# A change to a kernel

A Trainium2 kernel in Tile. Each change is traced through the code before it is run; then its result is given, and at the end why.

## The inputs

The reference program's inputs, by name, type and shape:

~~~text
x: float32 [6250, 128]
src: int32 [100000]
dst: int32 [100000]
edge_attr_16: float32 [100000, 16]
edge_type_8: int32 [100000]
edge_weight1: float32 [100000, 1]
L0_gnn_W_l: float32 [128, 128]
L0_gnn_b_l: float32 [128]
L0_gnn_W_r: float32 [128, 128]
L1_gnn_weight: float32 [8, 128, 128]
L1_gnn_bias: float32 [128]
L2_gnn_W: float32 [5, 256, 256]
L2_gnn_w_ih: float32 [768, 256]
L2_gnn_w_hh: float32 [768, 256]
L2_gnn_b_ih: float32 [768]
L2_gnn_b_hh: float32 [768]
L2_gnn_l0_w: float32 [256, 384]
L2_gnn_l0_b: float32 [256]
L2_gnn_l1_w: float32 [128, 256]
L2_gnn_l1_b: float32 [128]
L3_gnn_eW1: float32 [272, 128]
L3_gnn_eb1: float32 [128]
L3_gnn_eW2: float32 [128, 128]
L3_gnn_eb2: float32 [128]
L3_gnn_nW1: float32 [256, 128]
L3_gnn_nb1: float32 [128]
L3_gnn_nW2: float32 [128, 128]
L3_gnn_nb2: float32 [128]
~~~

## The kernel

This version passes the check below. Parts that the changes do not touch are left out, as marked.

~~~python
from contextlib import ExitStack
import concourse.bass as bass
import concourse.tile as tile
from concourse import mybir
from concourse.masks import make_identity
from concourse._compat import with_exitstack
F32 = mybir.dt.float32
BF16 = mybir.dt.bfloat16
I32 = mybir.dt.int32
AF = mybir.ActivationFunctionType
ALU = mybir.AluOpType
AX = mybir.AxisListType
P = 128
N, E, D = 6250, 100000, 128
NT = (N + P - 1) // P
NPAD = NT * P
EP, EC = 125, E // 125
EH = EC // 2
G = 2
GS = G * P
NG = E // GS + NT
W = NG * G
# ... lines 23 to 28 left out
RCH = 40
U = 12
US = 256
SU = 11
DW = 512
SLOTS = 18
NU = (N + U - 1) // U
NUR = 528
KH = (NT + 1) // 2
SLACK = 768
NK = (E + P - 1) // P
NKP = 7 * P
WB = 56
# ... lines 42 to 51 left out
def place(tc, sort, rows, ps, ident, ones, key_i, keep, last_i, k):
    nc = tc.nc
    jp = sort.tile([P, P], F32, name=f"jp{k}")
    nc.gpsimd.iota(jp, pattern=[[1, P]], base=0, channel_multiplier=-1, allow_small_or_imprecise_dtypes=True)
    before = sort.tile([P, P], F32, name=f"before{k}")
    nc.vector.tensor_scalar(before, jp, 0.0, None, op0=ALU.is_gt)
# ... lines 58 to 63 left out
    nc.gpsimd.iota(iota_g, pattern=[[1, NG]], base=0, channel_multiplier=0, allow_small_or_imprecise_dtypes=True)
    iota_p = sort.tile([P, 1], F32, name=f"iota_p{k}")
    nc.gpsimd.iota(iota_p, pattern=[[0, 1]], base=0, channel_multiplier=1, allow_small_or_imprecise_dtypes=True)
    def one_of(b, name):
        oh = sort.tile([EP, EC], BF16, tag="oh", bufs=3, name=name)
        nc.vector.tensor_scalar(oh, binf, float(b), None, op0=ALU.is_equal)
# ... lines 70 to 97 left out
    base = sort.tile([NT, 1], F32, tag="base", name=f"base{k}")
    nc.vector.tensor_copy(base, p_b[:NT, :1])
    base_s = sort.tile([NT, 1], F32, tag="base_s", name=f"base_s{k}")
    nc.vector.tensor_scalar(base_s, base, float(GS), None, op0=ALU.mult)
    pre = sort.tile([NT, EC], F32, tag="pre", name=f"pre{k}")
    nc.vector.scalar_tensor_tensor(pre, cur, base_s, cnt, op0=ALU.add, op1=ALU.subtract)
    first = sort.tile([NT, NG], F32, tag="first", name=f"first{k}")
    nc.vector.tensor_scalar(first, iota_g, base, None, op0=ALU.is_equal)
# ... lines 106 to 114 left out
    l0 = sort.tile([P, NT], F32, tag="l0", name=f"l0{k}")
    nc.vector.tensor_scalar(l0, p_l[:, :NT], 1.0, float(P), op0=ALU.subtract, op1=ALU.mult)
    nc.vector.tensor_scalar(last_i, l0, iota_p, None, op0=ALU.add)
# ... lines 118 to 137 left out
    nc.vector.scalar_tensor_tensor(row, p_i, float(W), t_i, op0=ALU.mult, op1=ALU.add)
    return row
@with_exitstack
def general(ctx: ExitStack, tc: tile.TileContext, a, out):
# ... lines 142 to 144 left out
    dram = ctx.enter_context(tc.tile_pool(name="dram", bufs=1, space=bass.MemoryType.DRAM))
# ... lines 146 to 150 left out
    nc.gpsimd.iota(iota_n, pattern=[[1, P]], base=0, channel_multiplier=0,
                   allow_small_or_imprecise_dtypes=True)
    iota_p = const.tile([P, 1], F32, name="iota_p")
    nc.gpsimd.iota(iota_p, pattern=[[0, 1]], base=0, channel_multiplier=1,
                   allow_small_or_imprecise_dtypes=True)
# ... lines 156 to 164 left out
    with tc.tile_pool(name="sort", bufs=1) as sort:
# ... lines 166 to 176 left out
        FB = 110
# ... lines 178 to 180 left out
        for w0 in range(0, W, FB):
            w1 = min(w0 + FB, W)
# ... lines 183 to 187 left out
        def scatter(rec, j, table, row, c, group):
            st = nc.gpsimd.indirect_dma_start(
                out=table, out_offset=bass.IndirectOffsetOnAxis(ap=row[:, c:c + 1], axis=0),
                in_=rec[:, j, :], in_offset=None)
            tc.declare_no_dep(st.ins, group=group, reason="rows of other edges")
            tc.add_to_no_dep_group(group, st.ins)
# ... lines 194 to 202 left out
        CB = 50
        attr = a["edge_attr_16"].rearrange("(p c) k -> p c k", p=EP)
        for c0 in range(0, EC, CB):
            at = sort.tile([EP, CB, 16], F32, tag="at", bufs=2, name=f"at{c0}")
# ... lines 207 to 304 left out
    with tc.tile_pool(name="l0", bufs=1) as l0:
# ... lines 306 to 351 left out
    with tc.tile_pool(name="l1", bufs=1) as l1:
# ... lines 353 to 380 left out
    with tc.tile_pool(name="l2", bufs=1) as l2:
# ... lines 382 to 393 left out
        w0 = load_w(l2, "l0_wT", 3, 256)
        b0 = load_c(l2, "l0_b", 2)
        w1 = load_w(l2, "l1_wT", 2, D)
        b1 = row_of("L2_gnn_l1_b", D)
        hT = l2.tile([P, 2, NPAD], F32, name="hT")
        wT_v = a["WT"].rearrange("l (k p) n -> l p k n", p=P)
        for layer in range(LAYERS):
            wT = l2.tile([P, 2, 256], F32, tag="wT", name=f"wT{layer}")
            nc.sync.dma_start(wT, wT_v[layer])
            wf = l2.tile([P, 2, 6 * D], F32, tag="wf", bufs=2, name=f"wf{layer}")
# ... lines 404 to 415 left out
            for t0, t1 in chunks:
                n = (t1 - t0) * P
                cs = slice(t0 * P, t1 * P)
                nm = f"{layer}_{t0}"
# ... lines 420 to 424 left out
                aT = l2.tile([P, 2, 512], F32, tag="aT", bufs=2, name=f"aT{nm}")
# ... lines 426 to 430 left out
                hold = [xT[:, cs]] if layer == 0 else [hT[:, 0, cs], hT[:, 1, cs]]
                new = []
# ... lines 433 to 481 left out
            y0 = l2.tile([P, 2, 512], F32, tag="aT", bufs=2, name=f"y0_{t0}")
# ... lines 483 to 498 left out
    with tc.tile_pool(name="l3", bufs=1) as l3:
# ... lines 500 to 522 left out
        for c0 in range(0, NG, RCH):
            c1 = min(c0 + RCH, NG)
# ... lines 525 to 530 left out
            for g in range(c0, c1):
# ... lines 532 to 534 left out
                aT = l3.tile([G * R2, P], F32, tag="aT3", bufs=3, name=f"aT3_{g}")
# ... lines 536 to 557 left out
        for t0, t1 in chunks:
# ... lines 559 to 564 left out
            aT = l3.tile([P, 512], F32, tag="aTn", bufs=2, name=f"aTn{t0}")
            nc.vector.tensor_copy(aT[:, :n], p[:, :n])
            p = ps(f"u_p{t0}")
            nc.tensor.matmul(p[:, :n], n1[:, 0, :], xT[:, t0 * P:t1 * P], start=True, stop=False)
            nc.tensor.matmul(p[:, :n], n1[:, 1, :], aT[:, :n], start=False, stop=True)
# ... lines 570 to 585 left out
def even(ctx: ExitStack, tc: tile.TileContext, a, out, rec_d, start_d, list_d, rc):
    nc = tc.nc
    const = ctx.enter_context(tc.tile_pool(name="fconst", bufs=1))
    dram = ctx.enter_context(tc.tile_pool(name="fdram", bufs=1, space=bass.MemoryType.DRAM))
# ... lines 590 to 593 left out
    nc.gpsimd.iota(iota_n, pattern=[[1, P]], base=0, channel_multiplier=0,
# ... lines 595 to 597 left out
    rec3_d = dram.tile([P * W3 + P * NK - E, R3], F32, name="rec3_d")
# ... lines 599 to 603 left out
    x1_d = dram.tile([NPAD, D], F32, name="x1_d")
    x2_d = dram.tile([NPAD, D], F32, name="x2_d")
    xT_d = dram.tile([P, NPAD], F32, name="xT_d")
    tab = [dram.tile([NPAD, 2 * D], F32, name="tab0")]
# ... lines 608 to 615 stand in the diff
    listed = [t for ts in sparse for t in ts]
    src_l = const.tile([P, len(listed), SLOTS], I32, name="src_l")
    loc_l = const.tile([P, len(listed), SLOTS], F32, name="loc_l")
    hots = [(i, j) for i in range(len(listed)) for j in range(SLOTS)]
    def split(pool, parts, v, shape, name, tag="rest"):
# ... lines 621 to 623 left out
        nc.scalar.copy(hi, v)
        nc.vector.tensor_tensor(r, v, hi, op=ALU.subtract)
        nc.scalar.copy(mid, r)
        nc.vector.tensor_tensor(lo, r, mid, op=ALU.subtract)
    def halve(parts, v):
        hi, lo = parts
        nc.scalar.copy(hi, v)
        nc.vector.tensor_tensor(lo, v, hi.bitcast(F32), op=ALU.subtract)
    def play(*events):
        for _, f in sorted((e for es in events for e in es), key=lambda e: e[0]):
# ... lines 634 to 654 left out
    def gather(dst, table, idx):
        nc.gpsimd.indirect_dma_start(out=dst, out_offset=None, in_=table,
                                     in_offset=bass.IndirectOffsetOnAxis(ap=idx, axis=0))
    def layer_norm(ys, dsts, nm):
# ... lines 659 to 664 left out
        v = work.tile([P, LNB], F32, tag="var", name=f"fvar{nm}")
        nc.vector.tensor_scalar(v[:, :m], mv[:, :m, 1], EPS, None, op0=ALU.add)
        r = work.tile([P, LNB], F32, tag="sq", name=f"fsd{nm}")
        nc.scalar.activation(r[:, :m], v[:, :m], AF.Sqrt)
        rs = work.tile([P, LNB], F32, tag="rs", name=f"frs{nm}")
        nc.vector.reciprocal(rs[:, :m], r[:, :m])
        for j, (y, d) in enumerate(zip(ys, dsts)):
# ... lines 672 to 675 left out
    with tc.tile_pool(name="f0", bufs=1) as l0, \
            tc.tile_pool(name="f0p", bufs=1, space=bass.MemoryType.PSUM) as psum:
# ... lines 678 to 691 left out
        for t0, t1 in chunks:
            xin = l0.tile([P, 4, D], F32, tag="xr", bufs=3, name=f"xin{t0}")
# ... lines 694 to 702 left out
        dst_l = l0.tile([P, len(listed), SLOTS], I32, name="dst_l")
        for i, ts in enumerate(sparse):
            _, at = nc.values_load_multi_w_load_instructions(
                start[0:1, NUR + 4 * i:NUR + 4 * i + len(ts)], engines=[ET.SP], min_val=0, max_val=E,
# ... lines 707 to 718 stand in the diff
        nc.gpsimd.iota(iota_k, pattern=[[1, KH * 2 * U]], base=0, channel_multiplier=0,
                       allow_small_or_imprecise_dtypes=True)
# ... lines 721 to 728 stand in the diff
                return
            d, b, n = blocks[i]
            recs[b] = rec = l0.tile([P, SU, 2, 2], F32, tag="recs", bufs=4, name=f"recs{b}")
            _, at = nc.values_load_multi_w_load_instructions(
                start[0:1, b:b + n], engines=[ET.SP], min_val=0, max_val=E,
                skip_runtime_bounds_check_because="counts of edges, none above their number")
            for u in range(n):
                nc.sync.dma_start(rec[:, u, :, :].rearrange("p j r -> p (j r)"),
                                  rec_d[bass.ds(at[u], US), :].rearrange("(p j) r -> p (j r)", p=P))
        def block_keys(i):
            if i >= len(blocks):
                return
            d, b, n = blocks[i]
            rec = recs.pop(b)
            keys[b] = key = l0.tile([P, SU, 2], F32, tag="key", bufs=3, name=f"key{b}")
            nc.vector.scalar_tensor_tensor(key[:, :n, :], rec[:, :n, :, 0], float(-1024 * b),
                                           iota_u[:, :n].unsqueeze(2).to_broadcast([P, n, 2]),
                                           op0=ALU.add, op1=ALU.subtract)
            ohss[b] = ohs = l0.tile([P, 2 * SU, P], BF16, tag="ohs", bufs=2, name=f"ohs{b}")
# ... lines 748 to 750 left out
        def hot_keys(b, u):
            ks = []
            for j in range(2):
                ohk = l0.tile([P, 2 * KH * U], BF16, tag="ohk", bufs=6, name=f"ohk{b}_{u}_{j}")
                nc.vector.tensor_scalar(ohk, iota_k, keys[b][:, u, j:j + 1], None, op0=ALU.is_equal)
                ks.append(ohk)
            hot[b, u] = ks
        def subtile(d, b, u, after):
            if after:
                hot_keys(*after)
# ... lines 761 to 775 stand in the diff
            if d >= len(dense):
                return
            parts[d, g] = xs = l0.tile([P, XG, 3, D], BF16, tag="xs", bufs=3, name=f"xs{d}_{g}")
            nc.sync.dma_start(xs.rearrange("p n q d -> p n (q d)"),
                              x_in[XG * g * P:XG * (g + 1) * P, :].rearrange("(n p) d -> p n d", p=P))
        def dense0(d, s):
# ... lines 782 to 784 left out
            for q in range(3):
                nc.tensor.matmul(sums["d", d], parts[d, g][:, s % XG, q, :], stages[d][:, s, :],
# ... lines 787 to 790 left out
            if s == NT - 1:
                aggT[dense[d]] = aT = l0.tile([P, DW], F32, tag="aT0", bufs=2, name=f"aT0_{d}")
                nc.scalar.copy(aT, sums.pop(("d", d)))
                del stages[d]
        def fetch0(k):
            if k >= len(hots):
                return
            i, j = hots[k]
            msgs[k] = msg = l0.tile([P, 3 * D], BF16, tag="msg", bufs=14, name=f"m0_{k}")
            gather(msg, x_in, src_l[:, i, j:j + 1])
        def hot0(k):
            if k >= len(hots):
                return
            i, j = hots[k]
            hot[k] = s = l0.tile([P, P], BF16, tag="S", bufs=8, name=f"s0_{k}")
            nc.vector.tensor_scalar(s, iota_h, loc_l[:, i, j:j + 1], None, op0=ALU.is_equal)
        def sparse0(k):
            i, j = hots[k]
# ... lines 809 to 813 left out
            nc.tensor.matmul(p[:, :3 * D], hot.pop(k), msgs.pop(k), start=(j == 0), stop=(j == SLOTS - 1))
            if j == SLOTS - 1:
                sums["t", listed[i]] = ag = l0.tile([P, D], F32, tag="ag0", bufs=4, name=f"ag0_{i}")
                nc.vector.tensor_reduce(ag, p[:, :3 * D].rearrange("p (q d) -> p d q", q=3), AX.X, ALU.add)
                del sums["s", i]
# ... lines 819 to 825 stand in the diff
            nc.scalar.copy(aggT[ts][:, j * P:(j + 1) * P], p[:, :P])
        def post(ts, at, by):
            m, n, r0 = len(ts), len(ts) * P, ts[0] * P
            h = {}
            ev = []
            def rows(d, w=D):
                return d[r0:r0 + n, :].rearrange("(n p) d -> p n d", p=P)
            def load():
                h["xr"] = xr = l0.tile([P, 4, D], F32, tag="xr", bufs=3, name=f"xr{r0}")
                if ts[-1] == NT - 1:
                    nc.vector.memset(xr[:, m - 1, :], 0.0)
                    nc.sync.dma_start(xr[:last, m - 1, :], a["x"][(NT - 1) * P:N, :])
                else:
                    nc.sync.dma_start(xr[:, :m, :], rows(a["x"]))
            def turn(key, name):
                p = ps(f"{name}_p{r0}")
                for j in range(m):
                    nc.tensor.transpose(p[:, j * P:(j + 1) * P], h[key][:, j, :], ident)
                h[name] = xT = l0.tile([P, DW], F32, tag=name, bufs=2, name=f"{name}{r0}")
                nc.scalar.copy(xT[:, :n], p[:, :n])
            def out1():
                aT = aggT.pop(ts)
                p = ps(f"ol_p{r0}")
                for j in range(m):
                    nc.tensor.matmul(p[:, j * D:(j + 1) * D], aT[:, j * P:(j + 1) * P], w_l[:, 0, :], start=True, stop=True)
                h["o"] = o = l0.tile([P, 4, D], F32, tag="o", bufs=2, name=f"fo{r0}")
                for j in range(m):
                    nc.vector.scalar_tensor_tensor(o[:, j, :], p[:, j * D:(j + 1) * D], rc[:, ts[j]:ts[j] + 1], b_l,
                                                   op0=ALU.mult, op1=ALU.add)
            def out2():
                o = h["o"]
                p = ps(f"or_p{r0}")
# ... lines 858 to 861 left out
                sq = l0.tile([P, 4, D], F32, tag="x0", bufs=2, name=f"fsq{r0}")
                nc.scalar.activation(sq[:, :m, :], o[:, :m, :], AF.Square)
                h["x"] = sq
            def norm():
                sq = h["x"]
                ss = l0.tile([P, 4], F32, tag="ss", bufs=2, name=f"fss{r0}")
                nc.vector.tensor_reduce(ss[:, :m], sq[:, :m, :], AX.X, ALU.add)
                nc.vector.tensor_scalar(ss[:, :m], ss[:, :m], 1e-24, None, op0=ALU.max)
                nrm = l0.tile([P, 4], F32, tag="nrm", bufs=2, name=f"fnrm{r0}")
                nc.scalar.activation(nrm[:, :m], ss[:, :m], AF.Sqrt)
                h["nrm"] = nrm
            def normed():
                o = h["o"]
                rn = l0.tile([P, 4], F32, tag="rn", bufs=2, name=f"frn{r0}")
                nc.vector.reciprocal(rn[:, :m], h["nrm"][:, :m])
                for j in range(m):
                    nc.vector.scalar_tensor_tensor(o[:, j, :], o[:, j, :], rn[:, j:j + 1], h["xr"][:, j, :],
                                                   op0=ALU.mult, op1=ALU.add)
                x = h["x"]
                layer_norm([o[:, j, :] for j in range(m)], [x[:, j, :] for j in range(m)], f"a{r0}")
                nc.sync.dma_start(rows(x1_d), x[:, :m, :])
            def product(j, i):
                ht = l0.tile([P, 512], F32, tag="ht", bufs=3, name=f"fht{r0}_{j}_{i}")
                p = ps(f"fhw_p{r0}_{j}_{i}")
                nc.tensor.matmul(p, h["xT1"][:, j * P:(j + 1) * P], wr_f[:, i * 512:(i + 1) * 512], start=True, stop=True)
                nc.scalar.copy(ht, p)
                t = ts[j]
                nc.sync.dma_start(hw_v[t * P:(t + 1) * P, 4 * i:4 * i + 4], ht.rearrange("p (r d) -> p r d", d=D))
            seq = [load, lambda: turn("xr", "xT0"), out1, out2, norm, normed, None, None, lambda: turn("x", "xT1"), None]
            for j in range(m):
                for i in range(2):
                    seq.append(lambda j=j, i=i: product(j, i))
            for k, f in enumerate(seq):
                if f:
                    ev.append((at + (by - at) * k / len(seq), f))
            return ev
        with tc.manual_schedule(engines=FOUR):
# ... lines 899 to 906 left out
            order = [(d, b, u) for d, b, n in blocks for u in range(n)]
            hot_keys(*order[0][1:])
            events = []
            for g in range(3):
                events.append((0.8, lambda g=g: parts_load(0, g)))
            for d in range(len(dense)):
                mine = [o for o in order if o[0] == d]
                for k, (_, b, u) in enumerate(mine):
# ... lines 915 to 917 left out
                    i = [x[1] for x in blocks].index(b)
                    if u == 0 and i:
                        events.append((t - 1e-6, lambda i=i: block_load(i + 1)))
                    if u == 7 and i:
                        events.append((t - 2e-6, lambda i=i: block_keys(i + 1)))
                    events.append((t, lambda d=d, b=b, u=u, nxt=nxt: subtile(d, b, u, nxt)))
# ... lines 924 to 942 stand in the diff
    with ExitStack() as ctx1:
        l1 = ctx1.enter_context(tc.tile_pool(name="f1", bufs=1))
        psum = ctx1.enter_context(tc.tile_pool(name="f1p", bufs=1, space=bass.MemoryType.PSUM))
# ... lines 946 to 952 left out
        lt = l1t.enter_context(tc.tile_pool(name="f1t", bufs=1))
        whole = E // P
        q = whole // P
        def raw(name, dtype, pad, s):
# ... lines 957 to 960 left out
            nc.sync.dma_start(t[whole - q * P:NK - q * P, q, :E - whole * P],
                              s[whole * P:E].rearrange("(o p) -> o p", o=1))
# ... lines 963 to 977 left out
        nc.vector.scalar_tensor_tensor(f_r, typ_r, float(NPAD), src_r, op0=ALU.mult, op1=ALU.add)
# ... lines 979 to 983 left out
        base = lt.tile([P, NKP], F32, name="base")
        nc.gpsimd.iota(base, pattern=[[8, NKP]], base=-WB, channel_multiplier=0, allow_small_or_imprecise_dtypes=True)
# ... lines 986 to 992 left out
        def layer1(c, p):
# ... lines 994 to 998 left out
            aT = l1.tile([P, 512], F32, tag="aT1", bufs=2, name=f"aT1_{c}")
# ... lines 1000 to 1017 left out
        def fused():
            for layer in range(LAYERS):
                wT = l1.tile([P, 2, 256], F32, tag="wT", name=f"f_wT{layer}")
                nc.sync.dma_start(wT, wT_v[:, layer])
                wf = l1.tile([P, 2, 6 * D], F32, tag="wf", name=f"f_wf{layer}")
# ... lines 1023 to 1035 left out
        def by_edge(t, v, c0, c1, w=1):
# ... lines 1037 to 1039 left out
            o, c1 = (P - 1) * NK, min(c1, E - (P - 1) * NK)
# ... lines 1041 to 1055 left out
        nc.gpsimd.iota(odd_i, pattern=[[0, 1]], base=0, channel_multiplier=1)
# ... lines 1057 to 1066 left out
        CA = 32
        def products():
            for c in range(0, NK, 8):
                if c % CA == 0:
                    n = min(CA, NK - c)
                    raw_at = sort.tile([P, CA, 16], F32, tag="at", name=f"f_at{c}")
# ... lines 1073 to 1075 left out
                    at = sort.tile([P, CA, 4, 16], F32R, tag="at4", bufs=2, name=f"f_at4_{c}")
# ... lines 1077 to 1085 left out
                aT = sort.tile([P, 512], F32R, tag="aT3", bufs=2, name=f"aT3_{c}")
# ... lines 1087 to 1103 left out
        for k in range(NK):
# ... lines 1105 to 1114 left out
            w0 = 8 * k - WB
            lo, hi = max(w0, 0), min(w0 + P, NPAD)
            for c in range(lo // 512, (hi - 1) // 512 + 1):
                c0, c1 = chunks[c][0] * P, chunks[c][1] * P
                if c not in sums:
                    sums[c] = ps(f"sum1_{c}", "sum", 3)
                    nc.tensor.matmul(sums[c][:, :c1 - c0], ident, zero[:, :c1 - c0], start=True, stop=False)
                x0, x1 = max(lo, c0), min(hi, c1)
                nc.tensor.matmul(sums[c][:, x0 - c0:x1 - c0], msg, s[:, x0 - w0:x1 - w0],
# ... lines 1124 to 1126 left out
        for _ in placed:
            pass
        for _ in made:
            pass
        for _ in fusing:
            pass
    with tc.tile_pool(name="f2", bufs=1) as l2, \
            tc.tile_pool(name="f2p", bufs=1, space=bass.MemoryType.PSUM) as psum:
# ... lines 1135 to 1137 left out
        bih = load_c(l2, "b_ih", 6)
        bhh = load_c(l2, "b_hh", 6)
        brz = l2.tile([P, 4], F32, name="f_brz")
        nc.vector.tensor_add(brz, bih[:, :4], bhh[:, :4])
# ... lines 1142 to 1155 stand in the diff
            abs_[layer, d, g] = ab = l2.tile([P, SG, DW], BF16, tag="ab", bufs=6, name=f"ab{layer}_{d}_{g}")
# ... lines 1157 to 1163 stand in the diff
            afs[layer, d, g] = af = l2.tile([P, SG, DW], F32R, tag="af", bufs=3, name=f"af{layer}_{d}_{g}")
            nc.scalar.copy(af[:, :m, :], abs_.pop((layer, d, g))[:, :m, :])
        def hs_load(layer, g):
            s0, s1 = 7 * g, 7 * g + 7
            rows = tab[table(layer)][s0 * P:s1 * P, :].rearrange("(n p) d -> p n d", p=P)
            if layer == 0:
                for q in range(2):
                    nc.sync.dma_start(hs[:, s0:s1, q, 0, :].bitcast(F32), rows[:, :, q * D:(q + 1) * D])
            else:
                nc.sync.dma_start(hs[:, s0:s1].rearrange("p n q k d -> p n (q k d)").bitcast(F32), rows)
# ... lines 1174 to 1180 stand in the diff
            if s == 0:
                for k in ks:
                    sums[layer, d, k] = ps(f"ag_p{layer}_{d}_{k}", "ag", 2)
            g = s // SG
# ... lines 1185 to 1193 left out
            if s == NT - 1:
                aggT[layer, 2 * d] = aT = l2.tile([P, 2, DW], F32, tag="aT", name=f"aT{layer}_{2 * d}")
                for k in ks:
                    nc.scalar.copy(aT[:, k, :], sums.pop((layer, d, k)))
        def fetch(layer, k):
            if k >= len(hots):
                return
            i, j = hots[k]
            w = 2 * D if layer == 0 else 4 * D
            msgs[layer, k] = msg = l2.tile([P, 4 * D], F32R, tag="msg", bufs=AHEAD + 1, name=f"m2_{layer}_{k}")
            gather(msg[:, :w].bitcast(F32), tab[table(layer)], src_l[:, i, j:j + 1])
        def hot2(layer, k):
            if k >= len(hots):
                return
            i, j = hots[k]
            hot[layer, k] = s = l2.tile([P, P], F32R, tag="S", bufs=8, name=f"s2_{layer}_{k}")
            nc.vector.tensor_scalar(s, iota_h, loc_l[:, i, j:j + 1], None, op0=ALU.is_equal)
        def sparse2(layer, k):
            w = D if layer == 0 else 2 * D
            i, j = hots[k]
            fetch(layer, k + AHEAD)
# ... lines 1215 to 1218 left out
            nc.tensor.matmul(p[:, :2 * w], hot.pop((layer, k)), msgs.pop((layer, k))[:, :2 * w],
                             start=(j == 0), stop=(j == SLOTS - 1))
            if j == SLOTS - 1:
                sums[layer, "a", i] = ag = l2.tile([P, 2 * D], F32, tag="ag", bufs=2, name=f"ag2_{layer}_{i}")
                nc.vector.tensor_reduce(ag[:, :w], p[:, :2 * w].rearrange("p (q d) -> p d q", q=2), AX.X, ALU.add)
                del sums[layer, "s", i]
        def turned(layer, i):
            ks = [0] if layer == 0 else [0, 1]
# ... lines 1227 to 1233 stand in the diff
            for k in ks:
                nc.tensor.transpose(p[:, k * P:(k + 1) * P], ag[:, k * D:(k + 1) * D], ident)
            nc.vector.tensor_copy(aggT[layer, c][:, :len(ks), x:x + P],
# ... lines 1237 to 1243 stand in the diff
            else:
                nc.sync.dma_start(t[:, :, :n], hT_d[c].rearrange("p (k n) -> p k n", k=2))
        def gates(layer, c, at, by):
            ks = [0] if layer == 0 else [0, 1]
            n = len(steps[c]) * P
            nm = f"{layer}_{c}"
            v = {}
# ... lines 1251 to 1257 stand in the diff
                    v[name, f] = ps(f"{name}{nm}_{f}")
                p = v[name, f]
                for i, k in enumerate(ks):
                    if of == "hold":
                        w, src = whh, v["hold"][:, k, :n]
                    else:
                        w, src = wfs[layer], aggT[layer, c][:, k, :n]
                    nc.tensor.matmul(p[:, :n], w[:, k, ms], src, start=(start and i == 0),
                                     stop=(stop and i == len(ks) - 1))
            def r_in(f):
                part("r", 0, f, "agg", False, True)
                v["R", f] = r = l2.tile([P, DW], F32, tag="r", bufs=2, name=f"r_{nm}_{f}")
                nc.scalar.activation(r[:, :n], v.pop(("r", f))[:, :n], AF.Sigmoid, bias=brz[:, f:f + 1])
            def h_in(f):
                part("h", 2, f, "hold", True, True)
# ... lines 1273 to 1277 left out
            def z_in(f):
# ... lines 1279 to 1281 left out
                v["Z", f] = z = l2.tile([P, DW], F32, tag="z", name=f"z_{nm}_{f}")
                nc.scalar.activation(z[:, :n], v.pop(("z", f))[:, :n], AF.Sigmoid, bias=brz[:, 2 + f:3 + f])
                v["N", f] = ng = l2.tile([P, DW], F32, tag="ng", name=f"ng_{nm}_{f}")
                nc.scalar.activation(ng[:, :n], r[:, :n], AF.Tanh, bias=bih[:, 4 + f:5 + f])
            def end(f):
                r, z, ng = v.pop(("R", f)), v.pop(("Z", f)), v.pop(("N", f))
                to = new[layer, c][:, f, :n]
                if f in ks:
                    nc.vector.tensor_sub(r[:, :n], v["hold"][:, f, :n], ng[:, :n])
                    nc.vector.tensor_mul(r[:, :n], r[:, :n], z[:, :n])
                    nc.vector.tensor_add(to, r[:, :n], ng[:, :n])
                else:
                    nc.vector.tensor_mul(r[:, :n], z[:, :n], ng[:, :n])
                    nc.vector.tensor_sub(to, ng[:, :n], r[:, :n])
            def done():
                del aggT[layer, c]
                nc.scalar.dma_start(hT_d[c].rearrange("p (k n) -> p k n", k=2), new[layer, c][:, :, :n])
            seq = [held]
            for f in range(2):
                seq += [lambda f=f: part("r", 0, f, "hold", True, False), lambda f=f: r_in(f), lambda f=f: h_in(f),
                        lambda f=f: i_in(f), lambda f=f: part("z", 1, f, "hold", True, False), lambda f=f: z_in(f),
                        lambda f=f: end(f)]
            seq += [None, done]
            return [(at - 0.12, lambda: hold_load(layer, c))] + [(at + (by - at) * k / len(seq), f) for k, f in enumerate(seq) if f]
        def rows(layer, c, at, by):
            ts = steps[c]
            ev = []
            for g in range(len(ts)):
                v = {}
                def turn(g=g, v=v):
                    p = ps(f"hr_p{layer}_{c}_{g}")
                    for k in range(2):
                        nc.tensor.transpose(p[:, k * P:(k + 1) * P], new[layer, c][:, k, g * P:(g + 1) * P], ident)
                    v["r2"] = r2 = l2.tile([P, 2, 2 * D], F32R, tag="r2", bufs=4, name=f"r2_{layer}_{c}_{g}")
                    halve([r2[:, q, :] for q in range(2)], p[:, :2 * D])
                    if g + 1 == len(ts):
                        del new[layer, c]
                def store(g=g, v=v):
                    nc.scalar.dma_start(tab[table(layer + 1)][(ts[0] + g) * P:(ts[0] + g + 1) * P, :],
                                        v.pop("r2").rearrange("p q d -> p (q d)").bitcast(F32))
                t = at + (by - at) * g / len(ts)
# ... lines 1323 to 1329 left out
        def scatter(c, apart=False):
            if apart:
                nc.gpsimd.memset(apart_by, 0.0)
            if c % CB == 0:
                rec_load(c // CB + 3)
            st = nc.gpsimd.indirect_dma_start(
                out=rec3_d, out_offset=bass.IndirectOffsetOnAxis(ap=row3[:, c:c + 1], axis=0),
# ... lines 1337 to 1346 stand in the diff
                add(-1, lambda g=g: hs_load(0, g))
            add(-0.9, lambda: wf_load(0))
            for g in range(6):
                add(-1, lambda g=g: ab_load(0, 0, g))
            for g in range(2):
                add(-0.5, lambda g=g: ab_cast(0, 0, g))
            for b in range(3):
                add(-0.5, lambda b=b: rec_load(b))
# ... lines 1355 to 1361 stand in the diff
                    if layer < LAYERS - 1:
# ... lines 1363 to 1382 stand in the diff
                        add(t + 0.03, lambda layer=layer, i=i: turned(layer, i))
                        c = chunk_of[listed[i]]
                        if listed[i] == steps[c][-1]:
                            events += gates(layer, c, t + 0.05, t + 0.17)
                            if layer < LAYERS - 1:
# ... lines 1388 to 1394 stand in the diff
    last3 = ctx.enter_context(tc.tile_pool(name="f3x", bufs=1))
    h = last3.tile([P, NT, D], F32, name="f_h")
    with tc.tile_pool(name="f2m", bufs=1) as l2, \
            tc.tile_pool(name="f2mp", bufs=1, space=bass.MemoryType.PSUM) as psum:
        w0 = load_w(l2, "l0_wT", 3, 256)
        b0 = load_c(l2, "l0_b", 2)
        w1 = load_w(l2, "l1_wT", 2, D)
        b1 = all_of(l2, "L2_gnn_l1_b", D)
        for c, ts in enumerate(steps):
            m, n, t0 = len(ts), len(ts) * P, ts[0]
# ... lines 1405 to 1408 left out
            xr = l2.tile([P, 4, D], F32, tag="xr2", bufs=3, name=f"xr2_{c}")
            nc.sync.dma_start(xr[:, :m, :], x2_d[t0 * P:t0 * P + n, :].rearrange("(n p) d -> p n d", p=P))
            y0 = l2.tile([P, 2, 512], F32, tag="y0", bufs=2, name=f"f_y0_{c}")
            cat = [hT[:, 0, :n], hT[:, 1, :n], xT[:, :n]]
            for f in range(2):
                p = psum.tile([P, 512], F32, tag="y0", bufs=4, name=f"f_y0_p{c}_{f}")
                for k in range(3):
                    nc.tensor.matmul(p[:, :n], w0[:, k, f * P:(f + 1) * P], cat[k], start=(k == 0), stop=(k == 2))
                nc.scalar.activation(y0[:, f, :n], p[:, :n], AF.Relu, bias=b0[:, f:f + 1])
            p = psum.tile([P, 512], F32, tag="y1", bufs=4, name=f"f_y1_p{c}")
            for j in range(m):
                for k in range(2):
                    nc.tensor.matmul(p[:, j * D:(j + 1) * D], y0[:, k, j * P:(j + 1) * P], w1[:, k, :],
                                     start=(k == 0), stop=(k == 1))
            for j in range(m):
                y = h[:, t0 + j, :]
                nc.vector.tensor_tensor(y, p[:, j * D:(j + 1) * D], b1, op=ALU.add)
                nc.vector.scalar_tensor_tensor(y, y, 0.0, xr[:, j, :], op0=ALU.max, op1=ALU.add)
            layer_norm([h[:, t, :] for t in ts], [h[:, t, :] for t in ts], f"c{c}")
    with tc.tile_pool(name="f3", bufs=1) as l3, \
            tc.tile_pool(name="f3p", bufs=1, space=bass.MemoryType.PSUM) as psum:
# ... lines 1430 to 1441 left out
        nc.gpsimd.iota(iota_w, pattern=[[1, 512]], base=0, channel_multiplier=0, allow_small_or_imprecise_dtypes=True)
        own = l3.tile([P, 4], F32, name="own_src")
        nc.gpsimd.iota(own, pattern=[[P, 4]], base=0, channel_multiplier=1, allow_small_or_imprecise_dtypes=True)
# ... lines 1445 to 1507 left out
        def add(i):
            m = groups[i][2]
            msg, rg = held[i]["msg"], held[i]["rg"]
            nc.vector.tensor_add(msg[:, :m, :], msg[:, :m, :], rg[:, :m, :D])
# ... lines 1512 to 1537 left out
        def first(i):
# ... lines 1539 to 1582 left out
        def gathered(i):
# ... lines 1584 to 1592 left out
            if stop:
                t0, t1 = chunks[c]
                aT = l3.tile([P, 512], F32, tag="aTn", bufs=2, name=f"f_aTn{c}")
# ... lines 1596 to 1621 left out
        with tc.manual_schedule(engines=FOUR):
            last_i = len(groups) - 1
            def at(i, f):
# ... lines 1625 to 1659 left out
def place_src(tc, sort, ps, ident, key_i, row):
    nc = tc.nc
    jp = sort.tile([P, P], F32, name="g_jp")
    nc.gpsimd.iota(jp, pattern=[[1, P]], base=0, channel_multiplier=-1, allow_small_or_imprecise_dtypes=True)
    before = sort.tile([P, P], F32, name="g_before")
    nc.vector.tensor_scalar(before, jp, 0.0, None, op0=ALU.is_gt)
# ... lines 1666 to 1671 left out
    first = sort.tile([NT, 1], F32, name="g_first")
# ... lines 1673 to 1679 left out
        nc.vector.tensor_scalar(oh, binf, float(b), None, op0=ALU.is_equal)
# ... lines 1681 to 1699 left out
    base = sort.tile([NT, 1], F32, name="g_base")
    nc.vector.tensor_add(base, p_b[:NT, :1], first)
    pre = sort.tile([NT, NK], F32, name="g_pre")
    nc.vector.scalar_tensor_tensor(pre, cur, base, cnt, op0=ALU.add, op1=ALU.subtract)
# ... lines 1704 to 1724 left out
    nc.vector.scalar_tensor_tensor(row, p_i, float(W3), t_i, op0=ALU.mult, op1=ALU.add)
    rest = P * NK - E
    beyond = sort.tile([1, rest], I32, name="g_beyond")
    nc.gpsimd.iota(beyond, pattern=[[1, rest]], base=P * W3, channel_multiplier=0)
# ... lines 1729 to 1732 left out
    nc.gpsimd.iota(q, pattern=[[0, 2]], base=0, channel_multiplier=1)
# ... lines 1734 to 1737 left out
    nc.gpsimd.iota(r, pattern=[[1, NT]], base=0, channel_multiplier=0)
# ... lines 1739 to 1745 left out
def gnn_kernel(ctx: ExitStack, tc: tile.TileContext, a, out):
    nc = tc.nc
    keep = ctx.enter_context(tc.tile_pool(name="keep", bufs=1))
    dram = ctx.enter_context(tc.tile_pool(name="pdram", bufs=1, space=bass.MemoryType.DRAM))
    rec_d = dram.tile([E + US, 2], F32, name="rec_d")
    start_d = dram.tile([NUR + 64], I32, name="start_d")
    list_d = dram.tile([2, E + SLOTS * P], I32, name="list_d")
# ... lines 1753 to 1755 left out
    with tc.tile_pool(name="prep", bufs=1) as prep, \
# ... lines 1757 to 1773 left out
        nc.gpsimd.iota(node, pattern=[[1, NPAD]], base=0, channel_multiplier=0, allow_small_or_imprecise_dtypes=True)
        own = prep.tile([P, NT], F32, name="own")
        nc.gpsimd.iota(own, pattern=[[P, NT]], base=0, channel_multiplier=1, allow_small_or_imprecise_dtypes=True)
        even_row = prep.tile([1, NUR], F32, name="even_row")
        nc.gpsimd.iota(even_row, pattern=[[E * U // N, NUR]], base=0, channel_multiplier=0,
                       allow_small_or_imprecise_dtypes=True)
# ... lines 1780 to 1787 left out
        nc.vector.tensor_scalar(row_f, p_r[:, :NT], float(EP - 1), None, op0=ALU.min)
# ... lines 1789 to 1791 left out
        for t in range(NT):
            g = prep.tile([P, EC], I32, tag="grow", bufs=6, name=f"grow{t}")
            nc.gpsimd.indirect_dma_start(out=g, out_offset=None, in_=dst_v,
                                         in_offset=bass.IndirectOffsetOnAxis(ap=row_i[:, t:t + 1], axis=0))
# ... lines 1796 to 1798 left out
        first = prep.tile([P, NT], F32, name="first")
        nc.vector.scalar_tensor_tensor(first, row_f, float(EC), inrow, op0=ALU.mult, op1=ALU.add)
        p_t = psum.tile([P, 512], F32, name="p_t")
        nc.tensor.transpose(p_t[:NT, :P], first, ident)
# ... lines 1803 to 1806 left out
        nc.vector.memset(tail, float(E))
# ... lines 1808 to 1816 left out
        at = prep.tile([1, NUR], F32, name="at")
        nc.vector.memset(at, float(E))
        whole = NPAD // U
        nc.sync.dma_start(at[:, :whole], node_d[:whole * U].rearrange("(o u k) -> o u k", o=1, k=U)[:, :, 0])
        at_i = prep.tile([1, NUR], I32, name="at_i")
        nc.vector.tensor_scalar(at_i, at, 0.0, float(E), op0=ALU.max, op1=ALU.min)
# ... lines 1823 to 1831 stand in the diff
        order = pre("order")
        nc.vector.tensor_tensor(order, d_f[:, :EC], d_f[:, 1:], op=ALU.is_gt)
        nc.vector.tensor_reduce(wrong[:EP, :], order, AX.X, ALU.max)
        p_w = psum.tile([P, 512], F32, name="p_w")
        miss = prep.tile([1, NUR], F32, name="miss")
        nc.vector.tensor_sub(miss[:, :NU], at[:, :NU], even_row[:, :NU])
# ... lines 1838 to 1840 left out
        nc.vector.tensor_scalar(amiss[:, 1:2], m[:, 0:1], float(SLACK), None, op0=ALU.is_gt)
        nc.vector.tensor_reduce(m[:, 1:2], miss[:, :NU], AX.X, ALU.min)
        nc.vector.tensor_scalar(amiss[:, 2:3], m[:, 1:2], float(-SLACK), None, op0=ALU.is_lt)
        room = prep.tile([1, NUR], F32, name="room")
        nc.vector.tensor_sub(room[:, :NU], at[:, 1:NU + 1], at[:, :NU])
        nc.vector.tensor_reduce(m[:, 2:3], room[:, :NU], AX.X, ALU.max)
        nc.vector.tensor_scalar(amiss[:, 3:4], m[:, 2:3], float(US), None, op0=ALU.is_gt)
# ... lines 1848 to 1851 left out
        per = prep.tile([EP, NT], F32, name="per")
        for t in range(NT):
            same = pre("same", BF16, tag="same", bufs=2)
            nc.vector.tensor_scalar(same, bins, float(t), 0.0, op0=ALU.is_equal, op1=ALU.add,
                                    accum_out=per[:, t:t + 1])
        jp = prep.tile([P, P], F32, name="p_jp")
        nc.gpsimd.iota(jp, pattern=[[1, P]], base=0, channel_multiplier=-1, allow_small_or_imprecise_dtypes=True)
        before = prep.tile([P, P], F32, name="p_before")
        nc.vector.tensor_scalar(before, jp, 0.0, None, op0=ALU.is_ge)
        upto, quad_of = chunk_masks(nc, prep, before, "p")
        nc.tensor.matmul(p_w[:NT, 4:5], per, ones_f[:EP, :], start=True, stop=True)
# ... lines 1863 to 1866 left out
        nc.gpsimd.iota(even_q, pattern=[[0, 1]], base=2048, channel_multiplier=2048,
# ... lines 1868 to 1872 left out
        nc.gpsimd.iota(last_t, pattern=[[0, 1]], base=0, channel_multiplier=1, allow_small_or_imprecise_dtypes=True)
        nc.vector.tensor_scalar(last_t, last_t, float(NT - 1), None, op0=ALU.is_equal)
# ... lines 1875 to 1951 left out
~~~

## The check

Each version is built for the chip and then run in the instruction-level simulator with its race detector on. The run must end, and the outputs must be finite and agree with the reference within bounds. A version can fail by a data race, a semaphore race, a deadlock, NaN or inf, wrong values, a read of memory that it has not written, or a refusal by the build. The simulator fills memory that was never written with NaN and refuses most reads of bytes that still belong to an earlier tile. Tile gives a tile its slot at its first write; tiles of one tag take their slots in the order in which the code first writes them, while other ready work may be reordered; a deadlock over slots is found when the kernel is built. The race detector takes semaphore waits and drains, with what follows from them, as order. Queue order serves between TensorE's matmuls and transposes, except in the row-tile case below; on another engine it does not order a compute instruction's write after an earlier compute instruction's read, whatever the distance. It also counts as data races, when nothing orders them, two engines on one PSUM bank and 32-partition quadrant, reads included; two matmuls from different row tiles of one tiling mode into one bank and quadrant; and two Pool instructions in which different Q7 cores both read or both write the same 16 partitions, the cores being counted from each operand's start partition. A wait on an engine's compute instruction covers its earlier compute instructions. Most reads of SBUF or PSUM bytes last written under another tensor's name are refused, padding included.

## Change 1, to the kernel above

~~~diff
--- before.py
+++ after.py
@@ -608,8 +608,8 @@
     tab += [dram.tile([NPAD, 4 * D], F32, name=f"tab{i}") for i in (1, 2)]
     wf_d = dram.tile([LAYERS * P, 12 * D], F32, name="wf_d")
     last = N - (NT - 1) * P
-    steps = [r for t in range(0, NT - 1, 6) for r in (range(t, t + 4), range(t + 4, t + 6))] + [range(NT - 1, NT)]
-    dense, sparse = steps[0:16:2], steps[1::2] + steps[16:]
+    steps = [r for t in range(0, NT, 7) for r in (range(t, t + 4), range(t + 4, t + 7))]
+    dense, sparse = steps[0::2], steps[1::2]
     chunk_of = {t: c for c, ts in enumerate(steps) for t in ts}
     adj_d = [dram.tile([P, NT * DW], BF16, name=f"adj_d{i}") for i in range(len(dense))]
     hT_d = [dram.tile([P, 2 * len(ts) * P], F32, name=f"hT_d{c}") for c, ts in enumerate(steps)]
@@ -707,12 +707,11 @@
                 skip_runtime_bounds_check_because="counts of edges, none above their number")
             for j in range(len(ts)):
                 for to, k in ((src_l, 0), (dst_l, 1)):
-                    nc.sync.dma_start(to[:, 2 * i + j, :], list_d[k, bass.ds(at[j], SLOTS * P)]
+                    nc.sync.dma_start(to[:, 3 * i + j, :], list_d[k, bass.ds(at[j], SLOTS * P)]
                                       .rearrange("(p s) -> p s", p=P))
         first_l = l0.tile([P, len(listed)], F32, name="first_l")
-        nc.gpsimd.iota(first_l[:, :16], pattern=[[6 * P, 8], [P, 2]], base=4 * P, channel_multiplier=0,
+        nc.gpsimd.iota(first_l, pattern=[[7 * P, 7], [P, 3]], base=4 * P, channel_multiplier=0,
                        allow_small_or_imprecise_dtypes=True)
-        nc.gpsimd.memset(first_l[:, 16:], float((NT - 1) * P))
         nc.vector.tensor_tensor(loc_l, dst_l, first_l.unsqueeze(2).to_broadcast([P, len(listed), SLOTS]),
                                 op=ALU.subtract)
         iota_k = l0.tile([P, KH * 2 * U], FP16, name="iota_k")
@@ -721,8 +720,10 @@
         iota_u = l0.tile([P, SU], F32, name="iota_u")
         nc.gpsimd.iota(iota_u, pattern=[[1024, SU]], base=0, channel_multiplier=0,
                        allow_small_or_imprecise_dtypes=True)
-        each = -(-DW // U)
-        blocks = [(d, ts[0] * P // U + u, min(SU, each - u)) for d, ts in enumerate(dense) for u in range(0, each, SU)]
+        blocks = []
+        for d, ts in enumerate(dense):
+            b0, b1 = ts[0] * P // U, -(-(ts[0] * P + DW) // U)
+            blocks += [(d, b, min(SU, b1 - b)) for b in range(b0, b1, SU)]
         recs, keys, ohss, stages, hot, msgs, sums, aggT, parts = ({} for _ in range(9))
         def block_load(i):
             if i >= len(blocks):
@@ -761,15 +762,15 @@
             if d not in stages:
                 stages[d] = l0.tile([P, 2 * KH, DW], BF16, tag="stage", bufs=2, name=f"stage{d}")
             c = (b + u) * U - dense[d][0] * P
-            w = min(U, DW - c)
+            c0, c1 = max(c, 0), min(c + U, DW)
             p = ps(f"adj_p{b}_{u}", "adj", 2, 1024)
             for j, ohk in enumerate(hot.pop((b, u))):
                 for q in range(2):
                     nc.tensor.matmul(p[:, q * 512:q * 512 + KH * U], ohss[b][:, 2 * u + j, :],
                                      ohk[:, q * KH * U:(q + 1) * KH * U], start=(j == 0), stop=(j == 1))
-            nc.scalar.copy(stages[d][:, :, c:c + w].rearrange("p (q b) d -> p q b d", q=2),
+            nc.scalar.copy(stages[d][:, :, c0:c1].rearrange("p (q b) d -> p q b d", q=2),
                            p.rearrange("p (q n) -> p q n", q=2)[:, :, :KH * U]
-                           .rearrange("p q (b d) -> p q b d", d=U)[:, :, :, :w])
+                           .rearrange("p q (b d) -> p q b d", d=U)[:, :, :, c0 - c:c1 - c])
         def stored(d):
             nc.sync.dma_start(adj_d[d].rearrange("p (t n) -> p t n", n=DW), stages[d][:, :NT, :])
         def parts_load(d, g):
@@ -819,7 +820,7 @@
         def turned0(t):
             ts = steps[chunk_of[t]]
             if t == ts[0]:
-                aggT[ts] = l0.tile([P, 2 * P], F32, tag="aT0s", bufs=2, name=f"aT0s_{t}")
+                aggT[ts] = l0.tile([P, 3 * P], F32, tag="aT0s", bufs=2, name=f"aT0s_{t}")
             j = t - ts[0]
             p = ps(f"agT_p{t}")
             nc.tensor.transpose(p[:, :P], sums.pop(("t", t)), ident)
@@ -924,19 +925,19 @@
                 events.append((d + 1, lambda d=d: stored(d)))
                 for s in range(NT):
                     events.append((d + 1 + (s + 0.5) / NT, lambda d=d, s=s: dense0(d, s)))
-                events += post(dense[d], d + 2.02, d + 2.95 if d < 7 else d + 2.5)
+                events += post(dense[d], d + 2.02, d + 2.95 if d < 6 else d + 2.5)
             for k in range(len(hots)):
-                t = 0.3 + 8.2 * (k + 0.5) / len(hots)
+                t = 0.3 + 7.2 * (k + 0.5) / len(hots)
                 events.append((t, lambda k=k: sparse0(k)))
                 i, j = hots[k]
                 if j == SLOTS - 1:
                     events.append((t + 0.05, lambda i=i: turned0(listed[i])))
                     ts = steps[chunk_of[listed[i]]]
                     if listed[i] == ts[-1]:
-                        events += post(ts, t + 0.08, t + 1.0 if i < 13 else t + 0.6)
+                        events += post(ts, t + 0.08, t + 1.0 if i < 18 else t + 0.6)
             for c in range(NC3):
                 w0, w1 = (c * K3 + KFULL, (c + 1) * K3) if c < NC3 - 1 else (c * K3, W3)
-                events.append((0.5 + c * 0.5, lambda w0=w0, w1=w1: nc.sync.dma_start(
+                events.append((0.5 + c * 0.4, lambda w0=w0, w1=w1: nc.sync.dma_start(
                     rec3_v[:, w0:w1, :], fill3.to_broadcast([P, w1 - w0, R3]))))
             play(events)
     later = ctx.enter_context(tc.tile_pool(name="flater", bufs=1))
@@ -1142,14 +1143,14 @@
         hs = l2.tile([P, NT, 2, 2, D], F32R, name="hs")
         wfs, abs_, afs, sums, aggT, new, hold, msgs, hot, recs = ({} for _ in range(10))
         AHEAD = 6
-        BETWEEN = 30
+        BETWEEN = 24
         apart_by = l2.tile([1, 1], F32, name="apart_by")
         CB = 2
         SG = 2
         NG2 = -(-NT // SG)
         def ab_load(layer, d, g):
             if g >= NG2:
-                layer, d, g = (layer, d + 1, g - NG2) if d < 7 else (layer + 1, 0, g - NG2)
+                layer, d, g = (layer, d + 1, g - NG2) if d < 6 else (layer + 1, 0, g - NG2)
             if layer == LAYERS:
                 return
             s0, s1 = g * SG, min(g * SG + SG, NT)
@@ -1157,7 +1158,7 @@
             nc.sync.dma_start(ab[:, :s1 - s0, :].rearrange("p s n -> p (s n)"), adj_d[d][:, s0 * DW:s1 * DW])
         def ab_cast(layer, d, g):
             if g >= NG2:
-                layer, d, g = (layer, d + 1, g - NG2) if d < 7 else (layer + 1, 0, g - NG2)
+                layer, d, g = (layer, d + 1, g - NG2) if d < 6 else (layer + 1, 0, g - NG2)
             if layer == LAYERS:
                 return
             m = min(SG, NT - g * SG)
@@ -1174,7 +1175,7 @@
         def table(layer):
             return 0 if layer == 0 else 1 + layer % 2
         def wf_load(layer):
-            wfs[layer] = wf = l2.tile([P, 2, 6 * D], F32, tag="wf", bufs=2, name=f"f_wf{layer}")
+            wfs[layer] = wf = l2.tile([P, 2, 6 * D], F32, tag="wf", name=f"f_wf{layer}")
             nc.sync.dma_start(wf.rearrange("p k n -> p (k n)"), wf_d[layer * P:(layer + 1) * P, :])
         def dense2(layer, d, s):
             ks = [0] if layer == 0 else [0, 1]
@@ -1227,7 +1228,7 @@
             t = listed[i]
             c = chunk_of[t]
             if t == steps[c][0]:
-                aggT[layer, c] = l2.tile([P, 2, 2 * P], F32, tag="aTs", bufs=2, name=f"aT{layer}_{c}")
+                aggT[layer, c] = l2.tile([P, 2, 3 * P], F32, tag="aTs", bufs=2, name=f"aT{layer}_{c}")
             x = (t - steps[c][0]) * P
             ag = sums.pop((layer, "a", i))
             p = ps(f"agT_p{layer}_{i}")
@@ -1237,7 +1238,7 @@
                                   p[:, :len(ks) * P].rearrange("p (k n) -> p k n", n=P))
         def hold_load(layer, c):
             n = len(steps[c]) * P
-            hold[layer, c] = t = l2.tile([P, 2, DW if n == DW else 2 * P], F32, tag="hold" + ("" if n == DW else "s"),
+            hold[layer, c] = t = l2.tile([P, 2, DW if n == DW else 3 * P], F32, tag="hold" + ("" if n == DW else "s"),
                                          name=f"hold{layer}_{c}")
             if layer == 0:
                 nc.sync.dma_start(t[:, 0, :n], xT_d[:, steps[c][0] * P:steps[c][0] * P + n])
@@ -1251,7 +1252,7 @@
             def held():
                 v["hold"] = hold.pop((layer, c))
                 kind = "" if n == DW else "s"
-                new[layer, c] = l2.tile([P, 2, DW if n == DW else 2 * P], F32, tag="new" + kind, name=f"new{nm}")
+                new[layer, c] = l2.tile([P, 2, DW if n == DW else 3 * P], F32, tag="new" + kind, name=f"new{nm}")
             def part(name, block, f, of, start, stop):
                 ms = slice((2 * block + f) * P, (2 * block + f + 1) * P)
                 if start:
@@ -1337,10 +1338,10 @@
                 in_=recs[c // CB][:, c % CB, :], in_offset=None)
             tc.declare_no_dep(st.ins, group="f_rec3", reason="rows of other edges")
             tc.add_to_no_dep_group("f_rec3", st.ins)
-        S0, SR = 0.6, 0.9
+        S0, SR = 0.6, 0.948
         with tc.manual_schedule(engines=FOUR):
             events = []
-            T = 8
+            T = 7
             def add(t, f):
                 events.append((t, f))
             for g in range(7):
@@ -1355,7 +1356,7 @@
             scattered = 0
             for layer in range(LAYERS):
                 o = layer * T
-                for d in range(8):
+                for d in range(T):
                     for s in range(NT):
                         add(o + d + (s + 0.5) / NT, lambda layer=layer, d=d, s=s: dense2(layer, d, s))
                     events += gates(layer, 2 * d, o + d + 1.005, o + d + 1.305)
@@ -1363,20 +1364,20 @@
                         events += rows(layer, 2 * d, o + d + 1.36, o + d + 1.48)
                 if layer < LAYERS - 1:
                     for g in range(6):
-                        add(o + 7 + (g + 1) / 7 + 0.02, lambda layer=layer, g=g: hs_load(layer + 1, g))
-                    add(o + 8.5, lambda layer=layer: hs_load(layer + 1, 6))
-                    add(o + 6.5, lambda layer=layer: wf_load(layer + 1))
+                        add(o + 6 + (g + 1) / 7 + 0.02, lambda layer=layer, g=g: hs_load(layer + 1, g))
+                    add(o + 7.5, lambda layer=layer: hs_load(layer + 1, 6))
+                    add(o + 7.6, lambda layer=layer: wf_load(layer + 1))
                 s0 = S0 if layer else 0.0
-                per = SR if layer else 0.93
+                per = SR if layer else 1.0
                 for k in range(AHEAD):
                     add(o + s0 - 0.05, lambda layer=layer, k=k: fetch(layer, k))
                 for k in range(6):
                     add(o + s0 - 0.05, lambda layer=layer, k=k: hot2(layer, k))
                 for k in range(len(hots)):
                     i, j = hots[k]
-                    t = o + s0 + per * (k + 0.5) / 36
+                    t = o + s0 + per * (k + 0.5) / 54
                     add(t, lambda layer=layer, k=k: sparse2(layer, k))
-                    if layer and k % 7 in (0, 2, 4, 6) and k + AHEAD < len(hots) and scattered < NK:
+                    if layer and k % 2 == 0 and k + AHEAD < len(hots) and scattered < NK:
                         add(t + 1e-6, lambda c=scattered: scatter(c))
                         scattered += 1
                     if j == SLOTS - 1:
@@ -1388,7 +1389,7 @@
                                 events += rows(layer, c, t + 0.2, t + 0.24)
                 if layer < LAYERS - 1:
                     for k in range(BETWEEN):
-                        add(o + s0 + per * 8.32 + 0.4 * k / BETWEEN, lambda c=scattered: scatter(c, True))
+                        add(o + s0 + per * 6.83 + 0.4 * k / BETWEEN, lambda c=scattered: scatter(c, True))
                         scattered += 1
             assert scattered == NK, scattered
             play(events)
@@ -1823,9 +1824,8 @@
         nc.sync.dma_start(start_d[:NUR].rearrange("(o n) -> o n", o=1), at_i)
         tiles_i = prep.tile([1, 16, 4], I32, name="tiles_i")
         nc.vector.memset(tiles_i, 0)
-        nc.vector.tensor_scalar(tiles_i[:, :8, :2], first[0:1, :48].rearrange("o (c q j) -> o c q j", q=3, j=2)[:, :, 2, :],
+        nc.vector.tensor_scalar(tiles_i[:, :7, :3], first[0:1, :49].rearrange("o (c q) -> o c q", q=7)[:, :, 4:],
                                 0.0, float(E), op0=ALU.max, op1=ALU.min)
-        nc.vector.tensor_scalar(tiles_i[:, 8, :1], first[0:1, NT - 1:NT], 0.0, float(E), op0=ALU.max, op1=ALU.min)
         nc.sync.dma_start(start_d[NUR:].rearrange("(o n) -> o n", o=1), tiles_i.rearrange("o c j -> o (c j)"))
         wrong = prep.tile([P, 1], F32, name="wrong")
         nc.vector.memset(wrong, 0.0)
~~~

### Trace

1. Hunks in order.
   - `steps`/`dense`/`sparse`: groups of 7 tiles, 4 dense and 3 sparse.
   - `src_l`/`dst_l` index `3 * i + j`; the `first_l` iota covers all columns and its memset goes.
   - `blocks`: per-chunk `b0`, `b1`. `subtile`: clipped columns `c0`, `c1` of `stages`.
   - `aT0s` widens to 3 * P. Event times in layer 0 move to 7 dense chunks.
   - `BETWEEN` 24; `d < 6` in `ab_load`/`ab_cast`; tag `wf` goes from 2 slots to 1; `aTs`, `holds`, `news` widen to 3 * P.
   - `SR`, `T`, the `hs_load`/`wf_load` times, and the scatter cadence.
   - `tiles_i`: a 7 x 3 pattern.

2. Chunking. NT = 49, so `range(0, NT, 7)` gives t = 0, 7, ..., 42, and `steps` has 14 entries. The first pair is 0..3 and 4..6, a middle pair is 21..24 and 25..27, and the last is 42..45 and 46..48. All 49 tiles are covered once. `dense` has 7 entries and `sparse` has 7 entries of 3, so `listed` has 21 and `hots` 21 * 18 = 378. Tile 48, the partial one (`last` = 6250 - 6144 = 106 rows), previously stood alone in its chunk and now is third of three. That placement needs a check wherever the code treats the last tile specially (step 9).

3. List tables. `first[0:1, :49]` viewed as 7 x 7 with `[:, :, 4:]` gives 7 x 3, matching `tiles_i[:, :7, :3]`; the rest is zero by memset. Reader: `start[0:1, NUR + 4 * i : ... + len(ts)]` with 3 words per group of 4, which agrees with row i of `tiles_i`. The iota `[[7 * P, 7], [P, 3]]` from 4 * P yields 512, 640, 768, then 1408, up to 5888, 6016, 6144 = 48 * 128, filling 21 columns. All columns have a writer, so dropping the memset leaves no gap.

4. Blocks. d = 0: b from 0 to 43. d = 1: 896 // 12 = 74, and ceil(1408 / 12) = 118, so 44 blocks with first c = 888 - 896 = -8; c0 = 0, c1 = 4, PSUM columns 8:12. Last c = 1404 - 896 = 508, c1 = 512, columns 0:4. d = 6: 448 to 491. Is every stage column written? Consecutive c step by 12 from at most 0, and the last c + 12 is at least 512, so yes. Names by b do not collide, since 118 < 149. Each last block has 10 or 11 subtiles, so the `u == 7` event exists for each.

5. Scatter count. NK = 782. `LAYERS` is unseen, but the old code's assertion fixes it: k < 300 with four of seven residues gives 42 * 4 + 3 = 171 per layer, plus 30 between; four scattering layers reach 782 by the cap, and a fifth would append 30 uncapped. So `LAYERS` is 5. New: even k below 372 gives 186. After layer 3, 3 * 186 + 4 * 24 = 654; layer 4 needs 128, capped at 782. The assertion holds.

6. Single `wf` slot. Does `wf_load(layer + 1)` at o + 7.6 come before a reader of the old one? The last dense gates run o + 7.005 to 7.305. The last sparse message, for later layers, is at 0.6 + 0.948 * 377.5 / 54 = 7.227, with gates ending by 7.40. All lie before 7.6. The next layer's first `gates` part is at o + 8.005. No cycle over the slot follows from the order.

7. Tables between layers. `hs_load(layer + 1, 5)` at 6.877 needs tiles 35..41: dense d = 5 rows end by 6.48, sparse i = 17 is at 0.6 + 0.948 * 323.5 / 54 = 6.279, rows to 6.52. The dense2 reads of those `hs` tiles end at 6 + 41.5 / 49 = 6.847, before 6.877. `hs_load` 6 at 7.5 follows rows ending near 7.48. The first `fetch` at 7.55 follows too.

8. Space. f2: `aTs` +2 * 1024, `holds` +1024, `news` +1024, const lists +576, `wf` -6144; the net shrinks. f0: `aT0s` +1024, `dst_l` +288, lists +576, `first_l` +16, about 1.9 KB; the pool's total cannot be formed from the printed lines.

9. The last tile in `post`. The lines read:
   `if ts[-1] == NT - 1:`
   `nc.vector.memset(xr[:, m - 1, :], 0.0)`
   `nc.sync.dma_start(xr[:last, m - 1, :], a["x"][(NT - 1) * P:N, :])`
   `else: nc.sync.dma_start(xr[:, :m, :], rows(a["x"]))`.
   For a middle call, ts = 25..27, the else branch fills `xr[:, :3, :]`. For the old last call m = 1, so row block 0 was the whole chunk. Now ts = 46..48 and m = 3: only `xr[:, 2, :]` is written. Who writes `xr[:, 0, :]` and `xr[:, 1, :]`? `load` is printed whole and has no other statement that writes; the next function is `turn`. Nothing in the `seq` before `turn("xr", "xT0")` writes them.

10. Are they read? `turn` loops `for j in range(m)` with `nc.tensor.transpose(p[:, j * P:(j + 1) * P], h[key][:, j, :], ident)`, so j = 0 and 1 read those bytes. `normed` also reads `h["xr"][:, j, :]` for j in range(m). The tag `xr` has 3 slots, already used by the `xin` tiles and by earlier `post` calls, so the bytes still belong to an earlier tile. The simulator refuses the read in `normed`. This happens on every schedule, since no instruction exists that writes them.

11. Order of faults. Blocks, lists, scatter count and the `wf` slot close in steps 3 to 7; the f0 space total stays unformed but its growth is small. The one certain fault is in layer 0 of the even path, at the post for tiles 46..48: two of the three blocks of `xr` that are read are not written under that tile. The forecast is a refused read of memory that still holds another tile's data.

Verdict before the run: it reads memory that it has not written, or goes out of bounds (chance of passing: 3 in 100).

### Result

The version read memory that it had not written, or went out of bounds.

~~~text
RuntimeError: Attempt to read data for sbuf tensor xr5888_10115 (id: 2059) accessed memory that's potentially conflicting with
  - xr3584_8548 (line 835, id: 1745)
~~~

## Trying a fix

Steps 9 and 10 hold: `xr5888` is the tile of `post` for chunk 46..48, 46 * 128 = 5888, and `xr3584` (line 835) is the earlier tile of that tag, for dense chunk 28..31. A repair must load blocks 0 and 1 under `xr5888`.

~~~diff
--- before.py
+++ after.py
@@ -835,4 +835,6 @@
                 h["xr"] = xr = l0.tile([P, 4, D], F32, tag="xr", bufs=3, name=f"xr{r0}")
                 if ts[-1] == NT - 1:
+                    if m > 1:
+                        nc.sync.dma_start(xr[:, :m - 1, :], a["x"][r0:(NT - 1) * P, :].rearrange("(n p) d -> p n d", p=P))
                     nc.vector.memset(xr[:, m - 1, :], 0.0)
                     nc.sync.dma_start(xr[:last, m - 1, :], a["x"][(NT - 1) * P:N, :])
~~~

The new DMA reads rows 5888 to 6143 of `a["x"]`, inside its 6250, and fills `xr[:, :2, :]`; the old two writes fill block 2, so every block that `turn` and `normed` read is written. No tile grows, and the first version already came through the build. The remaining risk is a later fault that this stop hid, in the layer pool's schedule or in a left-out line that treats tile 48 as a chunk of its own. Chance of passing: 82 in 100.

The patched version passed the check.

The patched version passed the check, not run on a chip: both blocks now have a writer, and the hidden later fault that the forecast feared did not show. The patch cures the fault. It gives up no part of the change and adds one DMA into bytes apart from the other two writes. The doubt about left-out lines was marked as one; no printed line shows another place to mend.

## Why change 1 failed

The rule is that a tile's name covers only what is written under it: for most reads, each block that a later loop over `range(m)` reads needs a write under that name on the path taken, whatever the slot held before; one write may cover several blocks.

Before the change `range(NT - 1, NT)` stood alone with m = 1, so block m - 1 was block 0 and the whole chunk. A chip, not run, would also be harmed: by the code, tiles 46 and 47 would take stale bytes in place of their input features.

The trace in hindsight. The forecast before the run was right. Steps 9 and 10 decided it, and both hold.

Two side claims also hold on a recount. Step 5 takes `LAYERS` as 5 from the old assertion: with up to 171 scatters in each layer after the first and 30 between layers, four layers fall short of 782 and six overshoot it, so the inference stands although the constant is left out. Step 7 gives 0.6 + 0.948 * 323.5 / 54 = 6.279, which recounts correctly.

Step 8 left the `f0` total unformed; the simulator reached this read, so the build had found room. The pass of the patched version settles the other doubts for the simulator.

To carry over. When a regrouping puts the special last tile into a larger group, check that the branch for that tile still writes the other blocks of the buffer which later loops over `range(m)` read.
